# Start-up and tail rework: two more x_b chunks built on the tensor engine, a share of the W2 scaling moved to GpSimd, reordered weight loads, and the last product summed directly by matmul

A Trainium2 kernel in raw Bass, reviewed for correctness before it was run.

## The reference

~~~python
import numpy as np
import jax
import jax.numpy as jnp
def _softmax(x, axis=-1):
    return jax.nn.softmax(x, axis=axis)
def _gelu(x):
    return jax.nn.gelu(x, approximate=True)
def _silu(x):
    return jax.nn.silu(x)
def _sigmoid(x):
    return jax.nn.sigmoid(x)
def _layernorm(x, axis=-1, eps=1e-05):
    m = jnp.mean(x, axis=axis, keepdims=True)
    v = jnp.var(x, axis=axis, keepdims=True)
    return (x - m) / jnp.sqrt(v + eps)
def _scatter_add(tgt, idx, src, axis=0):
    return tgt.at[idx].add(src)
def _segment_sum(src, seg, n):
    return jax.ops.segment_sum(src, seg, n)
kernel_name = 'mk_rec_standalone_d1_rec_r8_704400'
def setup_inputs(seed: int=0):
    np.random.seed(seed)
    _w = jnp.asarray
    def _rec_inputs():
        import jax
        import jax.numpy as jnp
        _rk = jax.random.key(seed)
        r_inputs = -0.00103678 + 1.00048 * jax.random.normal(jax.random.fold_in(_rk, 1), (512, 40, 16), jnp.float32)
        return r_inputs
    r_inputs = _rec_inputs()
    def _L0_rec_setup():
        import jax, jax.numpy as jnp
        import numpy as np
        B, M, D = (256, 40, 16)
        UNITS = [100, 100, 100]
        W_SCALE = 0.05
        key = jax.random.key(seed)
        ks = jax.random.split(key, 6)
        inputs = jax.random.normal(ks[0], (B, M, D), dtype=jnp.float32)
        W0 = jax.random.normal(ks[1], (M, M, UNITS[0]), dtype=jnp.float32) * W_SCALE
        W1 = jax.random.normal(ks[2], (M, UNITS[0], UNITS[1]), dtype=jnp.float32) * W_SCALE
        W2 = jax.random.normal(ks[3], (M, UNITS[1], UNITS[2]), dtype=jnp.float32) * W_SCALE
        b0 = jnp.zeros((UNITS[0],), dtype=jnp.float32)
        b1 = jnp.zeros((UNITS[1],), dtype=jnp.float32)
        b2 = jnp.zeros((UNITS[2],), dtype=jnp.float32)
        lin_w = jax.random.normal(ks[4], (sum(UNITS), 1), dtype=jnp.float32) * W_SCALE
        lin_b = jnp.zeros((1,), dtype=jnp.float32)
        return {'inputs': inputs, 'W0': W0, 'W1': W1, 'W2': W2, 'b0': b0, 'b1': b1, 'b2': b2, 'lin_w': lin_w, 'lin_b': lin_b}
    _L0_rec_all = _L0_rec_setup()
    _L0_rec_in = {k: v for k, v in _L0_rec_all.items() if k in ('W0', 'W1', 'W2', 'b0', 'b1', 'b2', 'lin_w', 'lin_b')}
    del _L0_rec_all
    return {'r_inputs': r_inputs, 'L0_rec_W0': _L0_rec_in['W0'], 'L0_rec_W1': _L0_rec_in['W1'], 'L0_rec_W2': _L0_rec_in['W2'], 'L0_rec_b0': _L0_rec_in['b0'], 'L0_rec_b1': _L0_rec_in['b1'], 'L0_rec_b2': _L0_rec_in['b2'], 'L0_rec_lin_w': _L0_rec_in['lin_w'], 'L0_rec_lin_b': _L0_rec_in['lin_b']}
def reference(r_inputs, L0_rec_W0, L0_rec_W1, L0_rec_W2, L0_rec_b0, L0_rec_b1, L0_rec_b2, L0_rec_lin_w, L0_rec_lin_b):
    import jax
    import jax.numpy as jnp
    def _L0_rec_ref(inputs, W0, W1, W2, b0, b1, b2, lin_w, lin_b):
        import jax, jax.numpy as jnp
        import numpy as np
        B, M, D = (256, 40, 16)
        UNITS = [100, 100, 100]
        W_SCALE = 0.05
        Ws = [W0, W1, W2]
        bs = [b0, b1, b2]
        base = inputs
        curr = base
        logit = []
        for Wk, bk in zip(Ws, bs):
            z = jnp.einsum('bid,bjd->bdij', base, curr)
            curr = jnp.einsum('bdij,ijh->bhd', z, Wk) + bk[None, :, None]
            logit.append(curr)
        pooled = jnp.sum(jnp.concatenate(logit, axis=1), axis=-1)
        out = pooled @ lin_w + lin_b
        return out
    y = _L0_rec_ref(r_inputs, L0_rec_W0, L0_rec_W1, L0_rec_W2, L0_rec_b0, L0_rec_b1, L0_rec_b2, L0_rec_lin_w, L0_rec_lin_b)
    return y
_drawn_inputs = setup_inputs
def setup_inputs(seed=0):
    import zlib
    import numpy as np
    out = dict(_drawn_inputs(seed))
    spreads = {'L0_rec_b0': (0.0, 0.1), 'L0_rec_b1': (0.0, 0.292), 'L0_rec_b2': (0.0, 0.294)}
    factors = {}
    for name, (base, spread) in spreads.items():
        noise = np.random.default_rng([zlib.crc32(name.encode()), seed]).standard_normal(out[name].shape)
        drawn = base * np.exp(spread * noise) if base else spread * noise
        out[name] = jnp.asarray(drawn.astype(out[name].dtype))
    for name, factor in factors.items():
        out[name] = (out[name] * factor).astype(out[name].dtype)
    return out
~~~

## The kernel before

This version passed the check below.

~~~python
from contextlib import ExitStack
import concourse.bass as bass
from concourse import mybir
B, M, D = 512, 40, 16
H = 100
F = M + 1
J = H + 1
T = 3
C = (F // 2 + 1) // T
K = T * F
U = D // 2
N = 2 * B
NCH = U * C
SLOTS = 2 * C
GATHER_AT = 1
LAG = 7
BODY = 2 * C
GI = 5
NG = M // GI + 1
DR = 64
DW = F + 2 + 3 * (C - 1)
SEL = (1, 2)
W1_CUTS = (0, 2, 4, 6, NG)
SMALL = DR + H + 3 + 128 + T * max(SEL)
WARM, WARM_2 = 20, 4
WQ_AT = (8, 8)
GATHER = [(side, t, i0, n) for i0, n in ((0, 32), (32, F - 32)) for t in range(T) for side in range(2)]
POOL_GATHERS = 3
VP = 4
VK = M // VP
WC_CUTS = (0, 1, 3, C)
WQ_CUTS = (0, 2, C)
def build(nc, xa, xw, w0_pairs, w1x, w2h, small, out):
    fp32, f32r = mybir.dt.float32, mybir.dt.float32r
    ALU, ACT = mybir.AluOpType, mybir.ActivationFunctionType
    with ExitStack() as ctx:
        def sb(name, shape, dt=fp32):
            return ctx.enter_context(nc.sbuf_tensor(name, shape, dt))
        def sem(name):
            return ctx.enter_context(nc.semaphore(name))
        z_high = sb("z_high", [128, SLOTS, N], f32r)
        z_low = sb("z_low", [128, SLOTS, N], f32r)
        xb_z = sb("xb_z", [128, C, N])
        x_a = sb("x_a", [128, 2, N])
        wc_high = sb("wc_high", [128, C * J], f32r)
        wc_low = sb("wc_low", [128, C * J], f32r)
        wq_high = sb("wq_high", [128, C * J], f32r)
        wq_low = sb("wq_low", [128, C * J], f32r)
        pair_sb = sb("pair_sb", [128, 2, C * J])
        w2_d = sb("w2_d", [112, F * J])
        w1_post = sb("w1_post", [112, F * J])
        v_kh = sb("v_kh", [H, M])
        small_sb = sb("small_sb", [112, SMALL])
        const_sb = sb("const_sb", [1, 1])
        ones = sb("ones", [J, 1])
        warm_sb = sb("warm_sb", [128, B], mybir.dt.bfloat16)
        acc = sb("acc", [J, N])
        out_sb = sb("out_sb", [1, B])
        v_sb = small_sb[0:J, 0:DR]
        lw3_rows = small_sb[0:H, DR:DR + H]
        lw3, b2 = (small_sb[0:H, DR + H + i:DR + H + i + 1] for i in range(2))
        linb = small_sb[0:1, DR + H + 2:DR + H + 3]
        select_sb = small_sb[0:F, DR + H + 3:]
        c1_sb = [w1_post[0:J, i * N:(i + 1) * N] for i in range(2)]
        prod = w1_post[0:J, 2 * N:3 * N]
        c1_ps = [ctx.enter_context(nc.psum_tensor(f"c1_ps{i}", [128, N], fp32)) for i in range(2)]
        q_ps = [ctx.enter_context(nc.psum_tensor(f"q_ps{i}", [128, N], fp32)) for i in range(2)]
        sel_ps = {SEL[0]: c1_ps[1], SEL[1]: c1_ps[0]}
        const_ps = q_ps[0][0:1, 0:1]
        warm_ps = q_ps[1][:, 0:B]
        d_ps = [t[:, h * B:(h + 1) * B] for t in (q_ps[1], q_ps[0]) for h in range(2)]
        out_ps = c1_ps[0][0:1, 0:B]
        d_dram = nc.dram_tensor("d_dram", [DR, DW * J], fp32, kind="Internal")
        xb_loaded = [sem(f"xb_loaded{c}") for c in range(C)]
        xa_loaded = [sem(f"xa_loaded{i}") for i in range(2)]
        w0_loaded = sem("w0_loaded")
        w1_loaded = [sem(f"w1_loaded{i}") for i in range(len(W1_CUTS) - 1)]
        w2_loaded = [sem(f"w2_loaded{i}") for i in range(VP)]
        small_loaded, selected = sem("small_loaded"), sem("selected")
        d_stored = sem("d_stored")
        dpair_loaded = [sem("dpair_loaded_sp"), sem("dpair_loaded_pool")]
        out_stored = sem("out_stored")
        w2_scaled, v_summed, v_copied = sem("w2_scaled"), sem("v_summed"), sem("v_copied")
        const_done = sem("const_done")
        const_copied = sem("const_copied")
        dgroup_done, dgroup_copied = sem("dgroup_done"), sem("dgroup_copied")
        wc_sums, wc_highs, wc_ready = sem("wc_sums"), sem("wc_highs"), sem("wc_ready")
        wq_sums, wq_highs, wq_ready = sem("wq_sums"), sem("wq_highs"), sem("wq_ready")
        filled, equals_cleared = sem("filled"), sem("equals_cleared")
        z_done, high_done, low_done = sem("z_done"), sem("high_done"), sem("low_done")
        c1_done, c1_psum_free, c1_copied = sem("c1_done"), sem("c1_psum_free"), sem("c1_copied")
        z_slots_free, q_psum_free = sem("z_slots_free"), sem("q_psum_free")
        acc_done = sem("acc_done")
        total_done, out_ready = sem("total_done"), sem("out_ready")
        block = ctx.enter_context(nc.Block())
        def d_rows(row, column, n, chunks, row_step, chunk_step):
            return bass.AP(tensor=d_dram, offset=(row * DW + column) * J,
                           ap=[[row_step * J, n], [chunk_step * J, chunks], [1, J]])
        def gather_d(eng, pieces, loaded):
            eng.wait_ge(equals_cleared, 1)
            eng.wait_ge(d_stored, 16 * 4)
            for side, t, i0, n in pieces:
                p, a, b = F * t + i0, i0 - t + 2, i0 + 2
                c0 = 1 if side == 1 and t == 0 else 0
                src = d_rows(a, b, n, C, DW + 1, T) if side == 0 else d_rows(b + T * c0, a, n, C - c0, DW + 1, T * DW)
                eng.dma_start(pair_sb[p:p + n, side, c0 * J:].rearrange("p (c j) -> p c j", j=J), src
                              ).then_inc(loaded, 16)
        @block.sync
        def _(sp):
            def load_xa(u, par):
                sp.dma_start(x_a[:, par, :], xa[:, bass.ds(u * N, N)]).then_inc(xa_loaded[par], 16)
            def load_xb(u, c):
                sp.dma_start(xb_z[:, c, :], xw[T * c:T * c + 128, bass.ds(u * N, N)]).then_inc(xb_loaded[c], 16)
            def load_w0():
                sp.dma_start(pair_sb[:, :, :], w0_pairs).then_inc(w0_loaded, 16)
            def load_w2(i):
                cols = slice(i * VK * H, (i + 1) * VK * H)
                sp.dma_start(w2_d[:, cols], w2h[:, cols]).then_inc(w2_loaded[i], 16)
            def load_w1(i):
                cols = slice(W1_CUTS[i] * GI * J, min(W1_CUTS[i + 1] * GI, F) * J)
                sp.dma_start(w1_post[:, cols], w1x[:, cols]).then_inc(w1_loaded[i], 16)
            sp.dma_start(small_sb[:, :], small).then_inc(small_loaded, 16)
            for i in range(VP):
                load_w2(i)
            load_xa(0, 0)
            load_xb(0, 0)
            load_w0()
            for i in range(len(W1_CUTS) - 1):
                load_w1(i)
            def store_d(column, i, n, rows=DR):
                sp.dma_start(d_dram[0:rows, column * J:(column + n) * J], w2_d[0:rows, i * J:(i + n) * J]
                             ).then_inc(d_stored, 16)
            load_xb(0, 3)
            load_xb(0, 4)
            sp.wait_ge(dgroup_copied, 4)
            store_d(2, 0, 4 * GI)
            store_d(F + 2, 0, T * (C - 1), 48)
            load_xb(0, 5)
            sp.wait_ge(dgroup_copied, NG)
            store_d(2 + 4 * GI, 4 * GI, F - 4 * GI)
            store_d(0, F - 2, 2)
            load_xb(0, 6)
            load_xa(1, 1)
            for c in range(C):
                if c == GATHER_AT:
                    gather_d(sp, GATHER[:-POOL_GATHERS], dpair_loaded[0])
                sp.wait_ge(low_done, c + 1)
                load_xb(1, c)
            with sp.Fori(0, U // 2 - 1) as it:
                for par in range(2):
                    u = it * 2 + (2 + par)
                    sp.wait_ge(z_done, (it * 2 + (1 + par)) * C)
                    load_xa(u, par)
                    for c in range(C):
                        sp.wait_ge(low_done, (it * 2 + (1 + par)) * C + (c + 1))
                        load_xb(u, c)
            sp.wait_ge(out_ready, 1)
            sp.dma_start(out, out_sb[:, :]).then_inc(out_stored, 16)
            sp.wait_ge(out_stored, 16)
        @block.vector
        def _(dve):
            def make_v(i):
                w2 = w2_d[0:H, i * VK * H:(i + 1) * VK * H].rearrange("h (k g) -> h k g", g=H)
                dve.wait_ge(w2_loaded[i], 16)
                nc.vector.tensor_tensor(w2, w2, lw3_rows.unsqueeze(1).to_broadcast([H, VK, H]),
                                        ALU.mult).then_inc(w2_scaled, 1)
                dve.wait_ge(w2_scaled, i + 1)
                nc.vector.tensor_reduce(out=v_kh[:, i * VK:(i + 1) * VK], in_=w2, op=ALU.add,
                                        axis=mybir.AxisListType.X).then_inc(v_summed, 1)
            def form(it, m):
                u, c = divmod(m, C)
                dve.wait_ge(xa_loaded[u % 2], it * 16 + 16 * (u // 2 + 1))
                if m in SEL:
                    dve.wait_ge(selected, SEL.index(m) + 1)
                    x_b = sel_ps[m][0:K, :]
                else:
                    dve.wait_ge(xb_loaded[c], it * 32 + 16 * (u + (0 if c in SEL else 1)))
                    x_b = xb_z[0:K, c, :]
                nc.vector.tensor_tensor(xb_z[0:K, c, :], x_a[0:K, u % 2, :], x_b, ALU.mult).then_inc(z_done, 1)
            def split(it, m):
                c = m % C
                dve.wait_ge(high_done, it * BODY + (m + 1))
                dve.wait_ge(z_slots_free, it * BODY + (m + 1))
                nc.vector.tensor_tensor(z_low[0:K, m % SLOTS, :], xb_z[0:K, c, :],
                                        z_high[0:K, m % SLOTS, :].bitcast(fp32), ALU.subtract).then_inc(low_done, 1)
            def product(it, u):
                dve.wait_ge(z_slots_free, it * BODY + (SLOTS + C * (u + 1)))
                dve.wait_ge(c1_copied, it * 2 + (u + 1))
                dve.wait_ge(acc_done, it * 2 + (u + 1))
                nc.vector.tensor_tensor(prod, q_ps[u % 2][0:J, :], c1_sb[u % 2], ALU.mult).then_inc(q_psum_free, 1)
                dve.wait_ge(q_psum_free, it * 2 + (u + 3))
                nc.vector.tensor_tensor(acc[:, :], acc[:, :], prod, ALU.add).then_inc(acc_done, 1)
            def steps(it, m0):
                for m in range(m0, m0 + BODY):
                    form(it, m)
                    if m > 0:
                        if m >= 20 and (m - 20) % C == 0:
                            product(it, (m - 20) // C)
                        split(it, m - 1)
            dve.wait_ge(small_loaded, 16)
            for i in range(VP):
                make_v(i)
            steps(0, 0)
            with dve.Fori(0, NCH // BODY - 1) as it:
                steps(it, BODY)
            split(0, NCH - 1)
            product(0, U - 2)
            product(0, U - 1)
        @block.scalar
        def _(act):
            def round_high(it, m):
                act.wait_ge(z_done, it * BODY + (m + 1))
                act.wait_ge(z_slots_free, it * BODY + (m + 1))
                nc.scalar.activation(z_high[0:K, m % SLOTS, :], xb_z[0:K, m % C, :], ACT.Copy).then_inc(high_done, 1)
            def copy_c1(it, u):
                act.wait_ge(c1_done, it * 2 + (u + 1))
                if u >= 1:
                    act.wait_ge(q_psum_free, it * 2 + (u + 1))
                nc.scalar.activation(c1_sb[u % 2], c1_ps[u % 2][0:J, :], ACT.Copy).then_inc(c1_copied, 1)
                act.wait_ge(c1_copied, it * 2 + (u + 1))
                act.sem_inc(c1_psum_free, 1)
            def copy_v():
                act.wait_ge(v_summed, VP)
                nc.scalar.activation(v_sb[0:H, 0:1], v_kh[:, M - 1:M], ACT.Copy)
                nc.scalar.activation(v_sb[0:H, 2:2 + M], v_kh[:, :], ACT.Copy)
                nc.scalar.activation(v_sb[0:H, F + 2:DR], v_kh[:, 0:DR - F - 2], ACT.Copy).then_inc(v_copied, 1)
            def copy_d(g):
                n = (GI if g < NG - 1 else 1) * J
                act.wait_ge(dgroup_done, g + 1)
                nc.scalar.activation(w2_d[0:DR, g * GI * J:g * GI * J + n], d_ps[g % 4][0:DR, 0:n],
                                     ACT.Copy).then_inc(dgroup_copied, 1)
            def weights_high(i, cuts, sums, high, highs):
                cols = slice(cuts[i] * J, cuts[i + 1] * J)
                act.wait_ge(sums, i + 1)
                nc.scalar.activation(high[0:K, cols], pair_sb[0:K, 0, cols], ACT.Copy).then_inc(highs, 1)
            act.wait_ge(const_done, 1)
            nc.scalar.activation(const_sb[:, :], const_ps, ACT.Identity, bias=linb,
                                 scale=float(D)).then_inc(const_copied, 1)
            copy_v()
            round_high(0, 0)
            weights_high(0, WC_CUTS, wc_sums, wc_high, wc_highs)
            round_high(0, 1)
            copy_d(0)
            copy_d(1)
            weights_high(1, WC_CUTS, wc_sums, wc_high, wc_highs)
            round_high(0, 2)
            copy_d(2)
            copy_d(3)
            weights_high(2, WC_CUTS, wc_sums, wc_high, wc_highs)
            round_high(0, 3)
            for g in range(4, NG):
                copy_d(g)
            act.wait_ge(dgroup_copied, NG)
            act.sem_inc(c1_psum_free, 2)
            act.sem_inc(q_psum_free, 2)
            for m in range(4, BODY):
                if m == 20 - LAG:
                    copy_c1(0, 0)
                for i in range(len(WQ_CUTS) - 1):
                    if WQ_AT[i] == m:
                        weights_high(i, WQ_CUTS, wq_sums, wq_high, wq_highs)
                round_high(0, m)
            with act.Fori(0, NCH // BODY - 1) as it:
                for m in range(BODY, 2 * BODY):
                    if (m - 20 + LAG) % C == 0:
                        copy_c1(it, (m - 20 + LAG) // C)
                    round_high(it, m)
            copy_c1(0, U - 1)
            act.wait_ge(total_done, 1)
            nc.scalar.activation(out_sb[:, :], out_ps, ACT.Identity, bias=const_sb[0:1, 0:1]).then_inc(out_ready, 1)
        @block.gpsimd
        def _(pool):
            nc.gpsimd.memset(ones[:, :], 1.0)
            nc.gpsimd.memset(warm_sb[:, :], 0.0).then_inc(filled, 1)
            nc.gpsimd.memset(acc[:, :], 0.0).then_inc(acc_done, 1)
            nc.gpsimd.sem_inc(z_slots_free, SLOTS)
            def weights(cuts, high, low, sums, highs, ready):
                for i in range(len(cuts) - 1):
                    cols = slice(cuts[i] * J, cuts[i + 1] * J)
                    nc.gpsimd.tensor_tensor(pair_sb[0:K, 0, cols], pair_sb[0:K, 0, cols], pair_sb[0:K, 1, cols],
                                            ALU.add).then_inc(sums, 1)
                    if i > 0:
                        low_half(i - 1, cuts, high, low, highs, ready)
                low_half(len(cuts) - 2, cuts, high, low, highs, ready)
            def low_half(i, cuts, high, low, highs, ready):
                cols = slice(cuts[i] * J, cuts[i + 1] * J)
                pool.wait_ge(highs, i + 1)
                nc.gpsimd.tensor_tensor(low[0:K, cols], pair_sb[0:K, 0, cols], high[0:K, cols].bitcast(fp32),
                                        ALU.subtract).then_inc(ready, 1)
            pool.wait_ge(w0_loaded, 16)
            weights(WC_CUTS, wc_high, wc_low, wc_sums, wc_highs, wc_ready)
            pool.wait_ge(wc_ready, len(WC_CUTS) - 1)
            nc.gpsimd.memset(pair_sb[0:F, 1, 0:J], 0.0).then_inc(equals_cleared, 1)
            gather_d(pool, GATHER[-POOL_GATHERS:], dpair_loaded[1])
            pool.wait_ge(dpair_loaded[0], 16 * (len(GATHER) - POOL_GATHERS))
            pool.wait_ge(dpair_loaded[1], 16 * POOL_GATHERS)
            weights(WQ_CUTS, wq_high, wq_low, wq_sums, wq_highs, wq_ready)
        @block.tensor
        def _(pe):
            def chunk_products(ps, high, low, m):
                c, slot = m % C, m % SLOTS
                for k, (w, z) in enumerate(((high, z_high), (low, z_high), (high, z_low))):
                    for h in range(2):
                        last = nc.tensor.matmul(ps[0:J, h * B:(h + 1) * B], w[0:K, c * J:(c + 1) * J],
                                                z[0:K, slot, h * B:(h + 1) * B],
                                                start=(c == 0 and k == 0), stop=(c == C - 1 and k == 2))
                return last
            def c1_chunk(it, m):
                u, c = divmod(m, C)
                if m == 0:
                    pe.wait_ge(z_done, max(SEL) + 1)
                if m in WC_CUTS[:-1]:
                    pe.wait_ge(wc_ready, WC_CUTS.index(m) + 1)
                pe.wait_ge(high_done, it * BODY + (m + 1))
                pe.wait_ge(low_done, it * BODY + (m + 1))
                if c == 0 and u >= 1:
                    pe.wait_ge(c1_psum_free, it * 2 + (u + 1))
                last = chunk_products(c1_ps[u % 2], wc_high, wc_low, m)
                if c == C - 1:
                    last.then_inc(c1_done, 1)
            def q_chunk(it, m):
                u, c = divmod(m, C)
                if m in WQ_CUTS[:-1]:
                    pe.wait_ge(wq_ready, WQ_CUTS.index(m) + 1)
                if c == 0:
                    pe.wait_ge(q_psum_free, it * 2 + (u + 1))
                chunk_products(q_ps[u % 2], wq_high, wq_low, m).then_inc(z_slots_free, 1)
            def select_xb(c):
                pe.wait_ge(xa_loaded[0], 16)
                pe.wait_ge(small_loaded, 16)
                for h in range(2):
                    last = nc.tensor.matmul(sel_ps[c][:, h * B:(h + 1) * B], select_sb[:, T * c:T * c + 128],
                                            x_a[0:F, 0, h * B:(h + 1) * B], start=True, stop=True)
                last.then_inc(selected, 1)
            def constant():
                nc.tensor.matmul(const_ps, lw3, b2, start=True, stop=True
                                 ).then_inc(const_done, 1)
            def d_group(g):
                n = (GI if g < NG - 1 else 1) * J
                if g == 0:
                    pe.wait_ge(v_copied, 1)
                    pe.wait_ge(const_copied, 1)
                if g in W1_CUTS:
                    pe.wait_ge(w1_loaded[W1_CUTS.index(g)], 16)
                if g >= 4:
                    pe.wait_ge(dgroup_copied, g - 3)
                nc.tensor.matmul(d_ps[g % 4][0:DR, 0:n], v_sb[:, :], w1_post[0:J, g * GI * J:g * GI * J + n],
                                 start=True, stop=True).then_inc(dgroup_done, 1)
            pe.wait_ge(small_loaded, 16)
            constant()
            pe.wait_ge(filled, 1)
            for _ in range(WARM):
                nc.tensor.matmul(warm_ps, warm_sb[:, 0:128], warm_sb[:, :], start=True, stop=True)
            select_xb(SEL[0])
            select_xb(SEL[1])
            for _ in range(WARM_2):
                nc.tensor.matmul(warm_ps, warm_sb[:, 0:128], warm_sb[:, :], start=True, stop=True)
            for g in range(NG):
                d_group(g)
            for m in range(LAG):
                c1_chunk(0, m)
            whole = (NCH - LAG) // BODY
            with pe.Fori(0, whole) as it:
                for m in range(LAG, LAG + BODY):
                    c1_chunk(it, m)
                    q_chunk(it, m - LAG)
            for m in range(LAG + whole * BODY, NCH):
                c1_chunk(0, m)
                q_chunk(0, m - LAG)
            for m in range(NCH - LAG, NCH):
                q_chunk(0, m)
            pe.wait_ge(filled, 1)
            pe.wait_ge(acc_done, U + 1)
            pe.wait_ge(c1_psum_free, U + 2)
            for h in range(2):
                last = nc.tensor.matmul(out_ps, ones[:, :], acc[:, h * B:(h + 1) * B], start=(h == 0), stop=(h == 1))
            last.then_inc(total_done, 1)
def kernel(r_inputs, L0_rec_W0, L0_rec_W1, L0_rec_W2, L0_rec_b0, L0_rec_b1, L0_rec_b2, L0_rec_lin_w, L0_rec_lin_b):
    import numpy as np
    import concourse.bacc as bacc
    from concourse.bass_utils import run_bass_kernel_spmd
    x, w0, w1, w2, b0, b1, b2, lw, lb = (np.asarray(a) for a in (
        r_inputs, L0_rec_W0, L0_rec_W1, L0_rec_W2, L0_rec_b0, L0_rec_b1, L0_rec_b2, L0_rec_lin_w, L0_rec_lin_b))
    f = x.dtype
    xt = np.ones((F, D * B), f)
    xt[:M] = x.transpose(1, 2, 0).reshape(M, D * B)
    p = np.arange(128)
    xa = np.ascontiguousarray(xt[(p % F - p // F) % F])
    xw = np.ascontiguousarray(xt[np.arange(128 + T * (C - 1)) % F])
    full = np.zeros((F, F, J), f)
    full[:M, :M, :H] = w0
    full[M, M, :H] = b0
    full[M, M, H] = 1
    rows = np.arange(K)
    a = (rows % F - rows // F) % F
    w0_pairs = np.zeros((128, 2, C, J), f)
    for c in range(C):
        b = (rows + T * c) % F
        w0_pairs[:K, 0, c] = full[a, b]
        w0_pairs[:K, 1, c] = full[b, a]
    w0_pairs[:F, 1, 0] = 0
    w1x = np.zeros((112, F, J), f)
    w1x[:H, :M, :H] = w1.transpose(2, 0, 1)
    w1x[:H, M, H] = b1
    w1x[H, M, :H] = lw[:H, 0]
    w2h = np.zeros((112, M, H), f)
    w2h[:H] = w2.transpose(1, 0, 2)
    small = np.zeros((112, SMALL), f)
    small[:H, [1, F + 1]] = lw[H:2 * H]
    small[H, [1, F + 1]] = 1
    small[:H, DR:DR + H] = lw[2 * H:, 0]
    small[:H, DR + H] = lw[2 * H:, 0]
    small[:H, DR + H + 1] = b2
    small[0, DR + H + 2] = lb[0]
    small[:F, DR + H + 3:] = np.arange(F)[:, None] == np.arange(128 + T * max(SEL))[None] % F
    arrays = {
        "xa": xa, "xw": xw, "w0_pairs": w0_pairs.reshape(128, 2, C * J), "w1x": w1x.reshape(112, F * J),
        "w2h": w2h.reshape(112, M * H), "small": small,
    }
    nc = bacc.Bacc("TRN2", target_bir_lowering=False, num_devices=1)
    args = {n: nc.dram_tensor(n, v.shape, mybir.dt.from_np(v.dtype), kind="ExternalInput").ap()
            for n, v in arrays.items()}
    out = nc.dram_tensor("out", (1, B), mybir.dt.float32, kind="ExternalOutput").ap()
    build(nc, out=out, **args)
    r = run_bass_kernel_spmd(nc, [arrays], core_ids=[0])
    return r.results[0]["out"].reshape(B, 1)
~~~

## The change

The change shortens the start and the end of the kernel. Chunks 5 and 6 of the first x_b are now produced by selection matmuls into `q_ps`, as chunks 1 and 2 already were in `c1_ps`, so two loads leave the start-up queue. W1 is loaded ahead of W0, and GpSimd scales one of the four W2 pieces. At the end the last product skips the accumulator add: its two halves go straight into the output matmul group as each becomes ready.

~~~diff
--- before.py
+++ after.py
@@ -18,13 +18,13 @@
 GI = 5
 NG = M // GI + 1
 DR = 64
 DW = F + 2 + 3 * (C - 1)
-SEL = (1, 2)
+SEL = (1, 2, 5, 6)
 W1_CUTS = (0, 2, 4, 6, NG)
 SMALL = DR + H + 3 + 128 + T * max(SEL)
 WARM, WARM_2 = 20, 4
-WQ_AT = (8, 8)
+WQ_AT = (9, 10)
 GATHER = [(side, t, i0, n) for i0, n in ((0, 32), (32, F - 32)) for t in range(T) for side in range(2)]
 POOL_GATHERS = 3
 VP = 4
 VK = M // VP
@@ -64,9 +64,9 @@
         c1_sb = [w1_post[0:J, i * N:(i + 1) * N] for i in range(2)]
         prod = w1_post[0:J, 2 * N:3 * N]
         c1_ps = [ctx.enter_context(nc.psum_tensor(f"c1_ps{i}", [128, N], fp32)) for i in range(2)]
         q_ps = [ctx.enter_context(nc.psum_tensor(f"q_ps{i}", [128, N], fp32)) for i in range(2)]
-        sel_ps = {SEL[0]: c1_ps[1], SEL[1]: c1_ps[0]}
+        sel_ps = dict(zip(SEL, (c1_ps[1], c1_ps[0], q_ps[0], q_ps[1])))
         const_ps = q_ps[0][0:1, 0:1]
         warm_ps = q_ps[1][:, 0:B]
         d_ps = [t[:, h * B:(h + 1) * B] for t in (q_ps[1], q_ps[0]) for h in range(2)]
         out_ps = c1_ps[0][0:1, 0:B]
@@ -79,9 +79,10 @@
         small_loaded, selected = sem("small_loaded"), sem("selected")
         d_stored = sem("d_stored")
         dpair_loaded = [sem("dpair_loaded_sp"), sem("dpair_loaded_pool")]
         out_stored = sem("out_stored")
-        w2_scaled, v_summed, v_copied = sem("w2_scaled"), sem("v_summed"), sem("v_copied")
+        w2_scaled, w2_scaled_pool = sem("w2_scaled"), sem("w2_scaled_pool")
+        v_summed, v_copied = sem("v_summed"), sem("v_copied")
         const_done = sem("const_done")
         const_copied = sem("const_copied")
         dgroup_done, dgroup_copied = sem("dgroup_done"), sem("dgroup_copied")
         wc_sums, wc_highs, wc_ready = sem("wc_sums"), sem("wc_highs"), sem("wc_ready")
@@ -90,10 +91,13 @@
         z_done, high_done, low_done = sem("z_done"), sem("high_done"), sem("low_done")
         c1_done, c1_psum_free, c1_copied = sem("c1_done"), sem("c1_psum_free"), sem("c1_copied")
         z_slots_free, q_psum_free = sem("z_slots_free"), sem("q_psum_free")
         acc_done = sem("acc_done")
-        total_done, out_ready = sem("total_done"), sem("out_ready")
+        last_done, total_done, out_ready = sem("last_done"), sem("total_done"), sem("out_ready")
         block = ctx.enter_context(nc.Block())
+        def w2_piece(i):
+            return w2_d[0:H, i * VK * H:(i + 1) * VK * H].rearrange("h (k g) -> h k g", g=H)
+        lw3_piece = lw3_rows.unsqueeze(1).to_broadcast([H, VK, H])
         def d_rows(row, column, n, chunks, row_step, chunk_step):
             return bass.AP(tensor=d_dram, offset=(row * DW + column) * J,
                            ap=[[row_step * J, n], [chunk_step * J, chunks], [1, J]])
         def gather_d(eng, pieces, loaded):
@@ -123,24 +127,22 @@
             for i in range(VP):
                 load_w2(i)
             load_xa(0, 0)
             load_xb(0, 0)
-            load_w0()
             for i in range(len(W1_CUTS) - 1):
                 load_w1(i)
+            load_w0()
             def store_d(column, i, n, rows=DR):
                 sp.dma_start(d_dram[0:rows, column * J:(column + n) * J], w2_d[0:rows, i * J:(i + n) * J]
                              ).then_inc(d_stored, 16)
             load_xb(0, 3)
             load_xb(0, 4)
             sp.wait_ge(dgroup_copied, 4)
             store_d(2, 0, 4 * GI)
             store_d(F + 2, 0, T * (C - 1), 48)
-            load_xb(0, 5)
             sp.wait_ge(dgroup_copied, NG)
             store_d(2 + 4 * GI, 4 * GI, F - 4 * GI)
             store_d(0, F - 2, 2)
-            load_xb(0, 6)
             load_xa(1, 1)
             for c in range(C):
                 if c == GATHER_AT:
                     gather_d(sp, GATHER[:-POOL_GATHERS], dpair_loaded[0])
@@ -158,15 +160,14 @@
             sp.dma_start(out, out_sb[:, :]).then_inc(out_stored, 16)
             sp.wait_ge(out_stored, 16)
         @block.vector
         def _(dve):
-            def make_v(i):
-                w2 = w2_d[0:H, i * VK * H:(i + 1) * VK * H].rearrange("h (k g) -> h k g", g=H)
+            def scale_w2(i):
                 dve.wait_ge(w2_loaded[i], 16)
-                nc.vector.tensor_tensor(w2, w2, lw3_rows.unsqueeze(1).to_broadcast([H, VK, H]),
-                                        ALU.mult).then_inc(w2_scaled, 1)
-                dve.wait_ge(w2_scaled, i + 1)
-                nc.vector.tensor_reduce(out=v_kh[:, i * VK:(i + 1) * VK], in_=w2, op=ALU.add,
+                nc.vector.tensor_tensor(w2_piece(i), w2_piece(i), lw3_piece, ALU.mult).then_inc(w2_scaled, 1)
+            def sum_v(i, scaled, n):
+                dve.wait_ge(scaled, n)
+                nc.vector.tensor_reduce(out=v_kh[:, i * VK:(i + 1) * VK], in_=w2_piece(i), op=ALU.add,
                                         axis=mybir.AxisListType.X).then_inc(v_summed, 1)
             def form(it, m):
                 u, c = divmod(m, C)
                 dve.wait_ge(xa_loaded[u % 2], it * 16 + 16 * (u // 2 + 1))
@@ -189,24 +190,37 @@
                 dve.wait_ge(acc_done, it * 2 + (u + 1))
                 nc.vector.tensor_tensor(prod, q_ps[u % 2][0:J, :], c1_sb[u % 2], ALU.mult).then_inc(q_psum_free, 1)
                 dve.wait_ge(q_psum_free, it * 2 + (u + 3))
                 nc.vector.tensor_tensor(acc[:, :], acc[:, :], prod, ALU.add).then_inc(acc_done, 1)
+            def last_product(h):
+                cols = slice(h * B, (h + 1) * B)
+                nc.vector.tensor_tensor(prod[:, cols], q_ps[1][0:J, cols], c1_sb[1][:, cols],
+                                        ALU.mult).then_inc(last_done, 1)
             def steps(it, m0):
                 for m in range(m0, m0 + BODY):
                     form(it, m)
                     if m > 0:
                         if m >= 20 and (m - 20) % C == 0:
                             product(it, (m - 20) // C)
                         split(it, m - 1)
             dve.wait_ge(small_loaded, 16)
-            for i in range(VP):
-                make_v(i)
+            scale_w2(0)
+            sum_v(0, w2_scaled, 1)
+            scale_w2(1)
+            sum_v(1, w2_scaled, 2)
+            scale_w2(3)
+            sum_v(2, w2_scaled_pool, 1)
+            sum_v(3, w2_scaled, 3)
             steps(0, 0)
             with dve.Fori(0, NCH // BODY - 1) as it:
                 steps(it, BODY)
             split(0, NCH - 1)
             product(0, U - 2)
-            product(0, U - 1)
+            dve.wait_ge(c1_copied, U)
+            dve.wait_ge(acc_done, U)
+            dve.wait_ge(z_slots_free, SLOTS + NCH)
+            last_product(0)
+            last_product(1)
         @block.scalar
         def _(act):
             def round_high(it, m):
                 act.wait_ge(z_done, it * BODY + (m + 1))
@@ -250,11 +264,13 @@
             round_high(0, 3)
             for g in range(4, NG):
                 copy_d(g)
             act.wait_ge(dgroup_copied, NG)
-            act.sem_inc(c1_psum_free, 2)
-            act.sem_inc(q_psum_free, 2)
             for m in range(4, BODY):
+                if m == 7:
+                    act.wait_ge(z_done, C)
+                    act.sem_inc(c1_psum_free, 2)
+                    act.sem_inc(q_psum_free, 2)
                 if m == 20 - LAG:
                     copy_c1(0, 0)
                 for i in range(len(WQ_CUTS) - 1):
                     if WQ_AT[i] == m:
@@ -278,16 +294,17 @@
                 for i in range(len(cuts) - 1):
                     cols = slice(cuts[i] * J, cuts[i + 1] * J)
                     nc.gpsimd.tensor_tensor(pair_sb[0:K, 0, cols], pair_sb[0:K, 0, cols], pair_sb[0:K, 1, cols],
                                             ALU.add).then_inc(sums, 1)
-                    if i > 0:
-                        low_half(i - 1, cuts, high, low, highs, ready)
-                low_half(len(cuts) - 2, cuts, high, low, highs, ready)
+                    low_half(i, cuts, high, low, highs, ready)
             def low_half(i, cuts, high, low, highs, ready):
                 cols = slice(cuts[i] * J, cuts[i + 1] * J)
                 pool.wait_ge(highs, i + 1)
                 nc.gpsimd.tensor_tensor(low[0:K, cols], pair_sb[0:K, 0, cols], high[0:K, cols].bitcast(fp32),
                                         ALU.subtract).then_inc(ready, 1)
+            pool.wait_ge(small_loaded, 16)
+            pool.wait_ge(w2_loaded[2], 16)
+            nc.gpsimd.tensor_tensor(w2_piece(2), w2_piece(2), lw3_piece, ALU.mult).then_inc(w2_scaled_pool, 1)
             pool.wait_ge(w0_loaded, 16)
             weights(WC_CUTS, wc_high, wc_low, wc_sums, wc_highs, wc_ready)
             pool.wait_ge(wc_ready, len(WC_CUTS) - 1)
             nc.gpsimd.memset(pair_sb[0:F, 1, 0:J], 0.0).then_inc(equals_cleared, 1)
@@ -307,9 +324,9 @@
                 return last
             def c1_chunk(it, m):
                 u, c = divmod(m, C)
                 if m == 0:
-                    pe.wait_ge(z_done, max(SEL) + 1)
+                    pe.wait_ge(z_done, SEL[1] + 1)
                 if m in WC_CUTS[:-1]:
                     pe.wait_ge(wc_ready, WC_CUTS.index(m) + 1)
                 pe.wait_ge(high_done, it * BODY + (m + 1))
                 pe.wait_ge(low_done, it * BODY + (m + 1))
@@ -356,8 +373,11 @@
             for _ in range(WARM_2):
                 nc.tensor.matmul(warm_ps, warm_sb[:, 0:128], warm_sb[:, :], start=True, stop=True)
             for g in range(NG):
                 d_group(g)
+            pe.wait_ge(dgroup_copied, NG)
+            select_xb(SEL[2])
+            select_xb(SEL[3])
             for m in range(LAG):
                 c1_chunk(0, m)
             whole = (NCH - LAG) // BODY
             with pe.Fori(0, whole) as it:
@@ -368,13 +388,15 @@
                 c1_chunk(0, m)
                 q_chunk(0, m - LAG)
             for m in range(NCH - LAG, NCH):
                 q_chunk(0, m)
-            pe.wait_ge(filled, 1)
-            pe.wait_ge(acc_done, U + 1)
+            pe.wait_ge(acc_done, U)
             pe.wait_ge(c1_psum_free, U + 2)
             for h in range(2):
-                last = nc.tensor.matmul(out_ps, ones[:, :], acc[:, h * B:(h + 1) * B], start=(h == 0), stop=(h == 1))
+                nc.tensor.matmul(out_ps, ones[:, :], acc[:, h * B:(h + 1) * B], start=(h == 0), stop=False)
+            for h in range(2):
+                pe.wait_ge(last_done, h + 1)
+                last = nc.tensor.matmul(out_ps, ones[:, :], prod[:, h * B:(h + 1) * B], start=False, stop=(h == 1))
             last.then_inc(total_done, 1)
 def kernel(r_inputs, L0_rec_W0, L0_rec_W1, L0_rec_W2, L0_rec_b0, L0_rec_b1, L0_rec_b2, L0_rec_lin_w, L0_rec_lin_b):
     import numpy as np
     import concourse.bacc as bacc
~~~

## The check

The check is the build for the chip, then a run in the instruction-level simulator with its race detector on. The run must end, and the outputs must be finite and agree with the reference within bounds. The ways it can end:

A. it passes
B. a data race: two accesses to the same memory (SBUF, PSUM or DRAM) that nothing orders, a PSUM bank conflict among them
C. a semaphore race: a wait that different increments can meet, or an increment or clear that is not ordered with a wait and can change what the wait sees
D. deadlock or hang: instructions wait on each other for ever, whether the build finds the cycle, the simulator stops, or the run times out
E. NaN or inf turns up in an output or on the way
F. wrong values: finite, but they differ from the reference by more than the check allows
G. a read of memory that was never written or still holds another tile's data, or an access out of bounds
H. the build refuses the kernel: no space, an operand or instruction that the hardware rules do not allow, or a check of the builder such as low-precision accumulation
I. the chip stops the program with an error

## The review, before the run

Constants: C=7, K=123, U=8, NCH=56, SLOTS=14, NG=9, SMALL=313.

**q_ps reused for selection (highest risk).** `d_ps`, `const_ps` and `warm_ps` share these banks.
- Before the write: `pe.wait_ge(dgroup_copied, NG)` precedes `select_xb(SEL[2])`, so ACT has evacuated every d group. `const_copied` was waited for in `d_group(0)`.
- Reader: `form(5)` and `form(6)` wait for `selected` at 3 and 4. `select_xb` runs four times with one increment each.
- Next writer: `q_chunk(0, 0)` waits for `q_psum_free >= 1`. ACT gives its 2 only after `act.wait_ge(z_done, C)`, which is forms 0 to 6. That orders both DVE reads before the PE write.
- `c1_ps[0]` is written from m=0 after `z_done >= SEL[1] + 1 = 3`, so forms 1 and 2 have read their banks. `c1_ps[1]` is written at m=7, behind `c1_psum_free >= 2`.
- While DVE reads `q_ps`, PE writes `c1_ps[0]` or the other q tensor, which are different banks.

**Deadlock from the later release.** PE chunks 0 to 6 have u=0 and wait for neither free semaphore. The first waits come at m=7.
- ACT at m=7 needs form 6, hence `selected` 4, hence `dgroup_copied` 9. The last copies follow `round_high(0, 3)`, which needs form 3 and `xb_loaded[3]`, issued before SP's first wait. There is no cycle.
- DVE blocks in `form(5)` after `split(3)`; nothing ACT needs for the copies lies beyond that point.

**x_a and xb_z.** The new selects read `x_a[0:F, 0]`. `load_xa(2, 0)` waits for `z_done >= 7`, and form 6 waited for `selected` 4, so the read is finished.
- `load_xb(0, 5)` and `load_xb(0, 6)` are gone, and `0 if c in SEL` lowers the wait: u=1 needs 16, u=2 needs 32. This matches the remaining loads.
- `load_xb(1, 5)` waits for `low_done >= 6`, after the round and split of chunk 5.
- The unloaded rows 123 to 127 are never read.

**Selection width.** Chunk 6 uses columns 18 to 146. `select_sb` has 128+18=146 columns, and the host fills the same count. Row p gives `xt[(T*c+p)%F]`, equal to `xw`.

**W2 scaling.** DVE raises `w2_scaled` to 1, 2, 3 for pieces 0, 1, 3, and the `sum_v` waits match. Piece 2 is written by GpSimd after `small_loaded` and `w2_loaded[2]`. `sum_v(2, w2_scaled_pool, 1)` orders it.
- `copy_v` still waits for `v_summed` 4, so `copy_d` cannot overwrite `w2_d` early. GpSimd touches only SBUF here.

**`weights` without interleaving.** Sum i+1 now follows low i, which waits for `highs` i+1. ACT issues high i before high i+1, so the pair alternates. At m=9 and m=10 ACT waits for `wq_sums` 1 and 2. The gathers need only `low_done >= 1`, `equals_cleared` and `d_stored` 64, all available without ACT passing m=9.

**Tail.** `acc_done` is 1 from the memset plus products 0 to 6, which makes 8 = U, as both PE and DVE wait for.
- `prod` is rewritten only after `acc_done >= U`, so the add of product 6 has finished reading it.
- `c1_copied >= 8` covers `c1_sb[1]`. `z_slots_free >= 70` is 14+56, so `q_ps[1]` is complete. U-1=7 is odd, so index 1 is right.
- `q_psum_free` ends at 9. Its largest wait is 9, in product 6, so the missing tenth increment harms nobody.
- `c1_psum_free >= 10` is 2+8, so `out_ps` in `c1_ps[0]` is free.
- The four output matmuls form one group, with only the first `start=True`. The Trainium skill's PSUM page says later ones then accumulate where the written bit is set, and all four cover the same 512 columns.
- Each half of `prod` waits for `last_done` h+1, and the halves are disjoint.
- The dropped `filled` wait is covered by the one before the warm-up matmuls.

**Space.** `small_sb` grows by 48 bytes per partition; the total is about 210.3 kB against about 208 KiB (about 212,800 bytes) usable, by the Trainium skill's SBUF page. PSUM stays at eight banks.

**Numerics.** The selection has one unit weight per column, and only the order of the final sum changes.

Least trusted: the release of `q_ps` through ACT's `z_done` wait and `sem_inc`. The counts close it.

Chances: A 91%, B 3%, C 1%, D 2%, E 0.5%, F 1%, G 0.5%, H 1%, I 0%.
Forecast: A.

## The result

The version passed the check.

## Which parts matter

Each of these was run through the same check:

- the change without its part at lines 254 to 290 (from `act.sem_inc(c1_psum_free, 2)`) of the kernel before: deadlocked ("DeadlockException: Deadlock detected! / simulate(): machine quiescent with 15 timeline(s) still parked — deadlock: /   core 0 I-250: parked on SemWait { wait: SyncWait { sync_type: semaphore, id: 125, ant_name: Some("w2_scaled_pool"), wait_mode: sem_ge_imm, wait_value: Some(1), wait_reg: None }, receive_overhead_ns: 7 }")
- the change without its part at lines 311 to 376 (from `pe.wait_ge(z_done, max(SEL) + 1)`) of the kernel before: deadlocked ("DeadlockException: Deadlock detected! / simulate(): machine quiescent with 9 timeline(s) still parked — deadlock: /   core 0 I-1242: parked on DeviceAcquire { device: Engine { engine: Pool, component: WAIT_STAGE }, role: OTHER, parts: DeviceParts { mask: 65535, mode: 0 } }")

## Why

The version passed. The two partial runs decide less than the passing run does, because each left out several edits at once.

**`q_ps` lent to the selection matmuls.** The same banks held the d groups. `d_group(8)` waits only for `dgroup_copied` 5, so the copies of groups 5 to 8 could still be pending. `pe.wait_ge(dgroup_copied, NG)`, with NG = 9, closes that before `select_xb(SEL[2])`. Without it, chunk 5 would overwrite groups 6 and 7, and chunk 6 groups 8 and 5, perhaps before ACT had read them (not run).

**Hand-back of `q_ps`.** Forms 5 and 6 wait for `selected` 3 and 4. ACT then passes `act.wait_ge(z_done, C)` before its `act.sem_inc(q_psum_free, 2)`, and `q_chunk(0, 0)` waits for `q_psum_free` 1.

The code holds a second ordering. `q_chunk(0, 0)` also waits for `wq_ready` 1. That needs `weights_high` at m = 9, which ACT reaches only after `round_high(0, 8)`, and that waits for `z_done` 9. So by the code a release left in its old place would still be ordered (not run). The run without lines 254 to 290 did restore the old place, but it deadlocked over something else.

**The selection itself.** The run without lines 311 to 376 lacks both new `select_xb` calls. By the code, DVE parks at `form(5)`, the sixth form, waiting for `selected` 3. PE, after its d groups, parks at the first `c1_chunk` on the restored `max(SEL) + 1` = 7. Only DVE's forms raise `z_done`, and no later `select_xb` exists.

That part also restores `pe.wait_ge(acc_done, U + 1)`, which needs 9. `acc_done` can reach only 1 + 7 = 8 now that the last product no longer adds into `acc`, so by the code this alone would hang. The tool line names a Pool WAIT_STAGE and so shows neither; by program order PE stops at the first `c1_chunk`, ahead of the tail wait.

**W2 on GpSimd.** The run without lines 254 to 290 lacks the GpSimd multiply. DVE parks at `sum_v(2, w2_scaled_pool, 1)`, and the tool names that semaphore and value 1. In the full version GpSimd multiplies piece 2 after waits on `small_loaded` and `w2_loaded[2]` alone, so it needs nothing from DVE. `copy_d` overwrites `w2_d` only after `v_summed` 4, so every piece has been read. Had DVE kept the old wait `w2_scaled` at i + 1 for piece 3, it would have needed 4 where only 3 come (not run).

**Dropped loads.** Chunks 5 and 6 lose their first load. `16 * (u + (0 if c in SEL else 1))` lowers their waits together with SEL, so the second trip waits for 16. Had SP kept the first loads, they could have written `xb_z` beside form 5, which no longer waits for them (not run).

**Tail.** `prod` is rewritten only after DVE's wait on `acc_done` U, so the add of product 6 has read it. `z_slots_free` 70 = 14 + 56 means that `q_ps[1]` is whole. PE reads each half of `prod` after `last_done` h + 1. Only the first of the four matmuls has `start=True`. On a chip, a `start=True` on the first `prod` matmul would have replaced the sum over `acc` instead of adding to it (not run).

**GpSimd order.** `low_half(i)` now waits for ACT before the next sum. ACT issues its highs in the same order; each waits for the sum already made, and by the code nothing queued ahead of it on ACT needs GpSimd's next sum, so the two alternate.

No run isolates the dropped loads, the reordered W1 and W0 loads, the release point or the alternation.

## On a chip

The simulator pass does not show how the closely spaced PE, ACT and DVE accesses to the reused PSUM banks behave on silicon, where the Trainium skill's PSUM page says that a same-bank, same-quadrant overlap of two engines is not arbitrated and raises an error, mostly with wrong data. By the code each hand-over of these banks between engines is ordered by a semaphore, and the two ACT `sem_inc` releases at m = 7 follow a wait on DVE's `z_done` counts, not merely ACT's own issue order. Nothing shown is a run on a chip.

## The review in hindsight

The forecast of A was right. The step that decided it was following `q_ps` through every owner: the `dgroup_copied` wait before the selects, `selected` 3 and 4 for the readers, and the `z_done` wait before the release. The tail counts (`acc_done` 8, `z_slots_free` 70, `q_psum_free` 9) closed the other risk, and the match of `w2_scaled_pool` with `sum_v(2, w2_scaled_pool, 1)` is the pairing that the first partial run broke.

One omission is small; the step itself was right. The review gave least trust to "the release of `q_ps` through ACT's `z_done` wait and `sem_inc`" and named no second ordering. The `wq_ready` wait in `q_chunk`, traced through `WQ_AT` = 9 and `round_high(0, 8)`, already orders forms 5 and 6 before the first `q_ps` write. Seeing it could have lowered that suspicion.

## What to carry to other kernels

When work moves to another engine, pair each new wait with the instructions that raise its semaphore: leaving out the GpSimd multiply parked `sum_v(2, w2_scaled_pool, 1)` for ever. When a PSUM bank is lent to a further use, list its owners in order and find the wait at each hand-over between engines, in both directions. When a step is removed from a counted chain, recount every wait on that semaphore, on every engine, up to the end of the kernel.
